# A change to a kernel

A Trainium2 kernel in raw Bass. Each change is traced through the code before it is run; then its result is given, and at the end why.

## The inputs

From the reference program:

~~~python
kernel_name = 'mk_prb_d1_jaxref_r8_a0e742'
~~~

The reference program's inputs, by name, type and shape:

~~~text
L0_attn_X: float32 [8, 256, 128]
L0_attn_W_q: float32 [128, 128]
L0_attn_W_k: float32 [128, 128]
L0_attn_W_v: float32 [128, 128]
L0_attn_b_q: float32 [128]
L0_attn_b_k: float32 [128]
L0_attn_b_v: float32 [128]
L0_ffn_Wqkv: float32 [6, 128, 3072]
L0_ffn_q_scale: float32 [6, 64]
L0_ffn_k_scale: float32 [6, 64]
L0_ffn_Wo: float32 [6, 1024, 128]
L0_ffn_ln_g: float32 [6, 128]
L0_ffn_ln_b: float32 [6, 128]
L0_ffn_W1: float32 [6, 128, 682]
L0_ffn_b1: float32 [6, 682]
L0_ffn_W2: float32 [6, 341, 128]
L0_ffn_b2: float32 [6, 128]
~~~

## The kernel

This version passes the check below. Parts that the changes do not touch are left out, as marked.

~~~python
from contextlib import ExitStack
import concourse.bass as bass
import numpy as np
from concourse import mybir
F32 = mybir.dt.float32
F32R = mybir.dt.float32r
BF16 = mybir.dt.bfloat16
ALU = mybir.AluOpType
ACT = mybir.ActivationFunctionType
AX = mybir.AxisListType
P = 128
SEQS, LEN = 8, 256
TILES = LEN // P
DEPTH, HEADS, DH, WIN = 6, 16, 64, 32
INNER = HEADS * DH
HD = DH // 2
PAIRS = HEADS // 2
HID = int(P * 4 * 2 / 3)
HCH = 3
HLAST = HID - 2 * P
STEPS = DEPTH * SEQS
CH = 512
CHH = CH // DH
QKV = 3 * INNER
WLOADS = 8
MASKED = -1.0e30
FIRST, LAST = 2, STEPS - 2
EPS = 1e-5
def nth(per, n, e):
    value = n * per + e
    if isinstance(value, int):
        return max(0, value)
    assert value.min_val > 0
    return value
def live(n):
    return not isinstance(n, int) or 0 <= n < STEPS
def program(nc, X, Wq, Wk, Wv, bq, bk, bv, Wqkv, q_scale, k_scale, Wo, ln_g, ln_b, W1, b1, W2, b2,
            rot_base, masks, ident_f, out):
    ctx = ExitStack()
    with ctx:
        def sb(name, cols, dt=F32):
            return ctx.enter_context(nc.sbuf_tensor(name, [P, cols], dt))
        def sem(name):
            return ctx.enter_context(nc.semaphore(name))
        ident = sb("ident", P)
        identh = sb("identh", P, BF16)
        identr = sb("identr", P, F32R)
        mask = sb("mask", 2 * 64, BF16)
        maskf = sb("maskf", 2 * 64)
        x_tok = sb("x_tok", SEQS * TILES * P)
        acc = sb("acc", SEQS * TILES * P)
        w_qkv = sb("w_qkv", 2 * QKV)
        w_o = sb("w_o", 2 * PAIRS * P)
        w_1 = sb("w_1", 2 * 2 * HID)
        w_2 = sb("w_2", 2 * HCH * P)
        b_1 = sb("b_1", 2 * 2 * HID)
        gain = sb("gain", DEPTH)
        shift = sb("shift", DEPTH)
        rbase = sb("rbase", 4 * TILES * DH)
        scales = sb("scales", 2 * DEPTH * DH)
        rtab = sb("rtab", DEPTH * 4 * TILES * DH)
        xin = sb("xin", TILES * P)
        xs = sb("xs", LEN)
        sq = sb("sq", 2 * CH)
        t1 = sb("t1", 2 * CH)
        t2 = sb("t2", 2 * CH)
        rot = sb("rot", TILES * 4 * CH)
        n2 = sb("n2", TILES * 2 * HEADS)
        n2c = sb("n2c", TILES * 2 * HEADS)
        rnorm = sb("rnorm", TILES * 2 * HEADS)
        minus_half = sb("minus_half", HEADS)
        eps = sb("eps", TILES)
        qz = sb("qz", PAIRS * 8 * 64)
        kt = sb("kt", PAIRS * (WIN + LEN))
        v = sb("v", TILES * INNER)
        vb = sb("vb", TILES * INNER)
        es = sb("es", 2 * CH)
        m8 = sb("m8", 2 * PAIRS, F32R)
        s8 = sb("s8", 2 * PAIRS)
# ... lines 80 to 84 left out
        stat = sb("stat", TILES * 6)
        mv = sb("mv", TILES * 2)
        ve = sb("ve", TILES)
        rstd = sb("rstd", TILES)
        xn = sb("xn", TILES * P)
        xg = sb("xg", LEN)
        gt = sb("gt", TILES * HID)
        am = sb("am", TILES * HID)
        ht = sb("ht", TILES * HCH * P)
        aw = sb("aw", 3 * P)
        abq = sb("abq", 2)
        abv = sb("abv", P)
        st0 = sb("st0", SEQS * TILES * 6)
        mv0 = sb("mv0", SEQS * TILES * 2)
        ve0 = sb("ve0", SEQS * TILES)
        rs0 = sb("rs0", SEQS * TILES)
        axin = sb("axin", LEN)
        ax = sb("ax", LEN)
        aq = sb("aq", LEN)
        ak = sb("ak", LEN)
        av = sb("av", 2 * LEN)
        am2 = sb("am2", TILES)
        ap_ = sb("ap_", TILES * LEN)
        as2 = sb("as2", TILES)
        ar2 = sb("ar2", TILES)
        apt = sb("apt", TILES * LEN)
        bank = [ctx.enter_context(nc.psum_tensor(f"bank{i}", [P, CH], F32)) for i in range(8)]
        pQ = bank[0:2]
        pT, pS, pP, pO, pF, pG = bank[2:8]
        pH = (pG, pF)
        pV = (pG, pG, pS, pO)
        s_const = sem("s_const")
        s_x = sem("s_x")
        s_w = sem("s_w")
        s_zero = sem("s_zero")
        s_rbase = sem("s_rbase")
        s_xready = sem("s_xready")
        s_xin = sem("s_xin")
        s_xt = sem("s_xt")
        s_xs = sem("s_xs")
        s_qk = sem("s_qk")
        s_vp = sem("s_vp")
        s_sq = sem("s_sq")
        s_t1 = sem("s_t1")
        s_rot = sem("s_rot")
        s_n2 = sem("s_n2")
        s_add = sem("s_add")
        s_n2c = sem("s_n2c")
        s_rn = sem("s_rn")
        s_qsc = sem("s_qsc")
# ... lines 135 to 178 left out
        s_out = sem("s_out")
        def layer(n):
            return n // SEQS
        def par(n):
            return (n // SEQS) % 2
        def tokens(t, n, T, k=1):
            return t[:, bass.ds((n % SEQS) * (TILES * P) + T * P, k * P)]
        def heads(a):
            return a.rearrange("p (h c) -> p h c", c=DH)
        def table(n, kind, T, half=None):
            off = layer(n) * (4 * TILES * DH) + (kind * TILES + T) * DH
            w = DH
            if half is not None:
                off, w = off + half * (DH // 2), DH // 2
            return rtab[:, bass.ds(off, w)].unsqueeze(1).to_broadcast([P, CHH, w])
        def over(a, k, w):
            return a.unsqueeze(2).to_broadcast([P, k, w])
# ... lines 196 to 200 left out
        def some(s):
            return not isinstance(s, int) or 0 <= s < SEQS
        block = ctx.enter_context(nc.Block())
        def chunk_of(i):
            return i * CH, (i if i < 4 else None)
        @block.sync
        def _(sp):
            sp.dma_start(acc[:, :].rearrange("p (s t c) -> p s t c", s=SEQS, t=TILES),
                         X.rearrange("s (t p) c -> p s t c", p=P)).then_inc(s_x, 16)
            for dst, src in ((ident[:, :], ident_f), (maskf[:, :], masks),
                             (rbase[:, :], rot_base),
                             (aw[:, 0:P], Wq), (aw[:, P:2 * P], Wk), (aw[:, 2 * P:3 * P], Wv),
                             (abq[:, 0:1], bq.rearrange("(p a) -> p a", a=1)),
                             (abq[:, 1:2], bk.rearrange("(p a) -> p a", a=1)),
                             (abv[:, :], bv.partition_broadcast(P)),
                             (scales[:, 0:DEPTH * DH], q_scale.rearrange("l c -> (l c)").partition_broadcast(P)),
                             (scales[:, DEPTH * DH:], k_scale.rearrange("l c -> (l c)").partition_broadcast(P)),
                             ):
                sp.dma_start(dst, src).then_inc(s_const, 16)
            for dst, src in ((gain, ln_g), (shift, ln_b)):
                sp.dma_start(dst[:, :], src.rearrange("l c -> c l"), allow_slow_non_contiguous=True)\
                  .then_inc(s_const, 16)
            def weights(l):
                p = l % 2
                sp.dma_start(w_qkv[:, bass.ds(p * QKV, QKV)], Wqkv[bass.ds(l * P, P), :]).then_inc(s_w, 16)
                sp.dma_start(w_o[:, bass.ds(p * PAIRS * P, PAIRS * P)].rearrange("p (a c) -> p a c", a=PAIRS),
                             Wo[bass.ds(l * INNER, INNER), :].rearrange("(a p) c -> p a c", p=P)).then_inc(s_w, 16)
                sp.dma_start(w_1[:, bass.ds(p * 2 * HID, 2 * HID)], W1[bass.ds(l * P, P), :]).then_inc(s_w, 16)
                for j in range(HCH):
                    rows = P if j < 2 else HLAST
                    sp.dma_start(w_2[0:rows, bass.ds(p * HCH * P + j * P, P)],
                                 W2[bass.ds(l * HID + j * P, rows), :]).then_inc(s_w, 16)
                sp.dma_start(w_2[HLAST:HLAST + 1, bass.ds(p * HCH * P + 2 * P, P)], b2[bass.ds(l, 1), :])\
                  .then_inc(s_w, 16)
                sp.dma_start(b_1[:, bass.ds(p * 2 * HID, 2 * HID)],
                             b1[bass.ds(l, 1), :].to_broadcast([P, 2 * HID])).then_inc(s_w, 16)
            weights(0)
            weights(1)
            def copy_v(n):
                sp.wait_ge(s_v, nth(4, n, 3))
                sp.dma_start(vb[WIN:P, 0:INNER], v[0:P - WIN, 0:INNER]).then_inc(s_vb0, 16)
                sp.wait_ge(s_ot, nth(4, n, 0))
                if isinstance(n, int) and n == 0:
                    sp.wait_ge(s_v, 4)
                sp.dma_start(vb[0:WIN, INNER:], v[P - WIN:P, 0:INNER]).then_inc(s_vb1, 16)
                sp.dma_start(vb[WIN:P, INNER:], v[0:P - WIN, INNER:]).then_inc(s_vb1, 16)
            sp.wait_ge(s_zero, 2)
            copy_v(0)
            with sp.Fori(1, SEQS) as n:
                copy_v(n)
            for l in range(1, DEPTH):
                for n in range(l * SEQS, l * SEQS + 3):
                    copy_v(n)
                if l < DEPTH - 1:
                    sp.wait_ge(s_xready, l * SEQS + SEQS)
                    weights(l + 1)
                with sp.Fori(l * SEQS + 3, (l + 1) * SEQS) as n:
                    copy_v(n)
            sp.wait_ge(s_fin, 1)
            sp.dma_start(out.rearrange("s (t p) c -> p s t c", p=P),
                         acc[:, :].rearrange("p (s t c) -> p s t c", s=SEQS, t=TILES)).then_inc(s_out, 16)
            sp.wait_ge(s_out, 16)
        NCONST = 13
        @block.gpsimd
        def _(pool):
            g = nc.gpsimd
            g.memset(minus_half[:, :], -0.5)
            g.memset(eps[:, :], EPS)
            g.memset(qz[:, :], 0.0)
            g.memset(kt[:, :], 0.0)
            g.memset(xs[:, :], 0.0)
            g.memset(xf[:, :], 0.0).then_inc(s_zero, 1)
            pool.wait_ge(s_l0, 2 * SEQS * TILES)
            g.tensor_scalar(ve0[:, :].unsqueeze(2), mv0[:, :].rearrange("p (k a) -> p k a", a=2)[:, :, 1:2],
                            EPS, 1.0, ALU.add, ALU.mult).then_inc(s_l0p, 1)
            pool.wait_ge(s_l0p, 1)
            g.tensor_tensor(rs0[:, :], ve0[:, :], minus_half[:, 0:SEQS * TILES], ALU.pow).then_inc(s_l0p, 1)
            pool.wait_ge(s_const, 16 * NCONST)
            rt = rtab[:, :].rearrange("p (l k t c) -> p l k t c", l=DEPTH, k=4, t=TILES)
            rb = rbase[:, :].rearrange("p (k t c) -> p k t c", k=4, t=TILES)
            sc = scales[:, :].rearrange("p (z l c) -> p z l c", z=2, l=DEPTH)
            for z in range(2):
                for T in range(TILES):
                    g.tensor_tensor(rt[:, :, 2 * z, T, :], sc[:, z],
                                    rb[:, 2 * z, T, :].unsqueeze(1).to_broadcast([P, DEPTH, DH]), ALU.mult)
                    for h in range(2):
                        last = g.tensor_tensor(
                            rt[:, :, 2 * z + 1, T, h * HD:(h + 1) * HD], sc[:, z, :, (1 - h) * HD:(2 - h) * HD],
                            rb[:, 2 * z + 1, T, h * HD:(h + 1) * HD].unsqueeze(1).to_broadcast([P, DEPTH, HD]),
                            ALU.mult)
            last.then_inc(s_rbase, 1)
            def add(n, T, m):
                i = 4 * T + m
                pool.wait_ge(s_rot, nth(8, n, i + 1))
                pool.wait_ge(s_qt, nth(8, n - 1, 4 * T + 4))
                b = (m % 2) * CH
                g.tensor_tensor(rot[:, i * CH:(i + 1) * CH], t1[:, b:b + CH], t2[:, b:b + CH], ALU.add)\
                 .then_inc(s_add, 1)
            def norms(n, T, k):
                w = slice((2 * T + k) * HEADS, (2 * T + k + 1) * HEADS)
                pool.wait_ge(s_n2c, nth(4, n, 2 * T + k + 1))
                if k:
                    pool.wait_ge(s_ksc, nth(4, n - 1, 2 * T + 2))
                g.tensor_tensor(rnorm[:, w], n2c[:, w], minus_half[:, :], ALU.pow).then_inc(s_rn, 1)
            def scale_q(n, T, m):
                pool.wait_ge(s_add, nth(8, n, 4 * T + m + 1))
                pool.wait_ge(s_rn, nth(4, n, 2 * T + 1))
                c = heads(rot[:, (4 * T + m) * CH:(4 * T + m + 1) * CH])
                r = rnorm[:, T * 2 * HEADS + m * CHH:T * 2 * HEADS + (m + 1) * CHH]
                g.tensor_tensor(c, c, over(r, CHH, DH), ALU.mult).then_inc(s_qsc, 1)
            def divide(n, u):
                pool.wait_ge(s_rec, nth(4, n, u + 1))
                e = heads(es[:, (u % 2) * CH:(u % 2 + 1) * CH])
                g.tensor_tensor(e, e, over(r8[:, (u % 2) * PAIRS:(u % 2 + 1) * PAIRS], PAIRS, DH), ALU.mult)\
                 .then_inc(s_p, 1)
            def rstd_(n):
                pool.wait_ge(s_mv, nth(2, n, 2))
                g.tensor_tensor(ve[:, :].unsqueeze(2), mv[:, :].rearrange("p (k a) -> p k a", a=2)[:, :, 1:2],
                                eps[:, :].unsqueeze(2), ALU.add).then_inc(s_ve, 1)
                pool.wait_ge(s_ve, nth(1, n, 1))
                g.tensor_tensor(rstd[:, :], ve[:, :], minus_half[:, 0:TILES], ALU.pow).then_inc(s_rstd, 1)
# ... lines 322 to 363 left out
        def _(act):
            a = nc.scalar
            act.wait_ge(s_const, 16 * NCONST)
            act.wait_ge(s_zero, 2)
            def first_copy_p(s):
                act.wait_ge(s_a["pt"], nth(1, s, 1))
                act.wait_ge(s_a["o"], nth(1, s - 1, 1))
                a.activation(apt[:, :], pP[:, :], ACT.Copy).then_inc(s_a["pte"], 1)
            def first_copy_x(s):
                act.wait_ge(s_a["t"], nth(1, s, 1))
                act.wait_ge(s_a["qkv"], nth(3, s - 1, 3))
                a.activation(ax[:, :], pT[:, 0:LEN], ACT.Copy).then_inc(s_a["x"], 1)
            def first_bias(s):
                act.wait_ge(s_a["qkv"], nth(3, s, 1))
                act.wait_ge(s_a["s"], nth(1, s - 1, 1))
                a.activation(aq[:, :], pQ[0][:, 0:LEN], ACT.Identity, bias=abq[:, 0:1]).then_inc(s_a["q"], 1)
                act.wait_ge(s_a["qkv"], nth(3, s, 2))
                a.activation(ak[:, :], pQ[1][:, 0:LEN], ACT.Identity, bias=abq[:, 1:2]).then_inc(s_a["k"], 1)
            def first_exps(s):
                act.wait_ge(s_a["neg"], nth(1, s, 1))
                act.wait_ge(s_a["pt"], nth(1, s - 1, 1))
                act.wait_ge(s_a["rec"], nth(1, s - 1, 1))
                for T in range(TILES):
                    a.activation(ap_[:, T * LEN:(T + 1) * LEN], pS[:, T * LEN:(T + 1) * LEN], ACT.Exp,
                                 scale=float(P) ** -0.5, bias=am2[:, T:T + 1],
                                 accum_out=as2[:, T:T + 1]).then_inc(s_a["exp"], 1)
            def first_attention(s):
                if some(s - 1):
                    first_copy_p(s - 1)
                if some(s + 1):
                    first_copy_x(s + 1)
                if some(s):
                    first_exps(s)
                if some(s + 1):
                    first_bias(s + 1)
            for s in (-1, 0, 1):
                first_attention(s)
            with act.Fori(2, SEQS - 1) as s:
                first_attention(s)
            for s in (SEQS - 1, SEQS):
                first_attention(s)
            def copy_in(n):
                act.wait_ge(s_xready, nth(1, n, 1))
                act.wait_ge(s_xt, nth(1, n - 1, 1))
                a.activation(xin[:, :], tokens(x_tok, n, 0, TILES), ACT.Copy).then_inc(s_xin, 1)
            def residual(n):
                act.wait_ge(s_mid, nth(2, n, 2))
                a.activation(tokens(x_tok, n, 0, TILES), xm[:, :], ACT.Copy).then_inc(s_res, 1)
            def shifted(n, T):
                act.wait_ge(s_xt, nth(1, n, 1))
                act.wait_ge(s_vp, nth(4, n - 1, 2 * T + 2))
                a.activation(xs[0:64, T * P:(T + 1) * P], pT[0:64, T * P:(T + 1) * P], ACT.Copy).then_inc(s_xs, 1)
                lo = max(1, T * P)
                a.activation(xs[64:P, lo:(T + 1) * P], pT[64:P, lo - 1:(T + 1) * P - 1], ACT.Copy)\
                 .then_inc(s_xs, 1)
            def square(n, T, m):
                i = 4 * T + m
                act.wait_ge(s_qk, nth(8, n, i + 1))
                act.wait_ge(s_n2, nth(8, n, i - 1))
                a.activation(sq[:, (m % 2) * CH:(m % 2 + 1) * CH], pQ[m % 2][:, :], ACT.Square).then_inc(s_sq, 1)
            def copy_v(n, T, c):
                act.wait_ge(s_vp, nth(4, n, 2 * T + c + 1))
                act.wait_ge(s_av, nth(4, n - 1, 2 * T + 1))
                act.wait_ge(s_vb1, nth(32, n - 1, 32))
                if T == 0:
                    act.wait_ge(s_vb0, nth(16, n - 1, 16))
                a.activation(v[:, T * INNER + c * CH:T * INNER + (c + 1) * CH], pV[2 * T + c][:, :], ACT.Copy)\
                 .then_inc(s_v, 1)
            def take_qk(n, T, g):
                act.wait_ge(s_qt, nth(8, n, 4 * T + g + 1))
                act.wait_ge(s_s, nth(4, n - 1, 2 if T == 0 and g < 2 else 4))
                pr = slice(4 * (g % 2), 4 * (g % 2) + 4)
                src = pT[:, :].rearrange("p (a w q) -> p a w q", a=4, w=4)
                if g < 2:
                    for h in range(2):
                        r = slice(64 * h, 64 * h + 64)
                        a.activation(qz5[r, pr, 4 * T:4 * T + 4, h, :], src[r], ACT.Copy).then_inc(s_qte, 1)
                else:
                    a.activation(kt3[:, pr, WIN + T * P:WIN + (T + 1) * P],
                                 pT[:, :].rearrange("p (a t) -> p a t", a=4), ACT.Copy).then_inc(s_qte, 1)
            def exps(n, u):
                act.wait_ge(s_sub, nth(4, n, u + 1))
                act.wait_ge(s_pt, nth(4, n, u - 1))
                a.activation(es[:, (u % 2) * CH:(u % 2 + 1) * CH], pS[:, :], ACT.Exp, scale=8.0)\
                 .then_inc(s_exp, 1)
            def take_p(n, u):
                act.wait_ge(s_pt, nth(4, n, u + 1))
                act.wait_ge(s_av, nth(4, n, u - 1))
                src = pP[:, :].rearrange("p (a s c) -> p a s c", a=4, s=2)
                for odd in range(2):
                    for s in range(2):
                        a.activation(pz4[64 * s:64 * s + 64, u % 2, odd::2, s, :],
                                     src[64 * odd:64 * odd + 64, :, s, :], ACT.Copy).then_inc(s_pte, 1)
            def take_o(n, u):
                T, al = u // 2, 1 - u % 2
                act.wait_ge(s_av, nth(4, n, u + 1))
                act.wait_ge(s_wo, nth(2, n - 1, T + 1))
                a.activation(ot6[:, :, T, :, al, :], pO[:, :].rearrange("p (a s q) -> p a s q", a=PAIRS, s=2),
                             ACT.Copy).then_inc(s_ot, 1)
            def shifted_f(n):
                act.wait_ge(s_f1, nth(1, n, 1))
                a.activation(xf[0:64, :], pF[0:64, 0:LEN], ACT.Copy).then_inc(s_xf, 1)
                a.activation(xf[64:P, 1:LEN], pF[64:P, 0:LEN - 1], ACT.Copy).then_inc(s_xf, 1)
            def gelu(n):
                act.wait_ge(s_gt, nth(2, n, 2))
                a.activation(gt[:, :], gt[:, :], ACT.Gelu).then_inc(s_gg, 1)
            def take_h(n):
                act.wait_ge(s_f5, nth(1, n, 1))
                for T in range(TILES):
                    o = T * HCH * P
                    a.activation(ht[:, o:o + 2 * P], pH[T][:, 0:2 * P], ACT.Copy).then_inc(s_ht, 1)
                    a.activation(ht[0:HLAST, o + 2 * P:o + 3 * P], pH[T][0:HLAST, 2 * P:3 * P], ACT.Copy)\
                     .then_inc(s_ht, 1)
            def iteration(n):
                nx, m = n + 1, n - 1
                if live(n):
                    copy_v(n, 1, 1)
                if live(nx):
                    shifted(nx, 0)
                if live(m):
                    take_p(m, 3)
                if live(nx):
                    shifted(nx, 1)
                    square(nx, 0, 0)
                if live(n):
                    exps(n, 0)
                if live(m):
                    take_o(m, 3)
                if live(m - 1):
                    take_h(m - 1)
                if live(nx):
                    square(nx, 0, 1)
                if live(n):
                    take_p(n, 0)
# ... lines 498 to 549 left out
            for n in range(-1, FIRST):
                iteration(n)
            with act.Fori(FIRST, LAST) as n:
                iteration(n)
            for n in range(LAST, STEPS + 2):
                iteration(n)
        @block.vector
        def _(dve):
            d = nc.vector
            d.memset(vb[:, :], 0.0)
            d.memset(pz[:, :], 0.0)
            d.memset(ht[:, :], 1.0)
            dve.wait_ge(s_const, 16 * NCONST)
            d.tensor_copy(identh[:, :], ident[:, :])
            d.tensor_copy(identr[:, :], ident[:, :])
            d.tensor_copy(mask[:, :], maskf[:, :]).then_inc(s_zero, 1)
            dve.wait_ge(s_x, 16)
            for k in range(SEQS * TILES):
                d.bn_stats(st0[:, k * 6:(k + 1) * 6], acc[:, k * P:(k + 1) * P]).then_inc(s_l0, 1)
            dve.wait_ge(s_l0, SEQS * TILES)
            for k in range(SEQS * TILES):
                d.bn_aggr(mv0[:, k * 2:(k + 1) * 2], st0[:, k * 6:(k + 1) * 6]).then_inc(s_l0, 1)
            dve.wait_ge(s_l0p, 2)
            for s in range(SEQS):
                for k in range(TILES * s, TILES * (s + 1)):
                    last = d.tensor_scalar(x_tok[:, k * P:(k + 1) * P], acc[:, k * P:(k + 1) * P],
                                           mv0[:, 2 * k:2 * k + 1], rs0[:, k:k + 1], ALU.subtract, ALU.mult)
                last.then_inc(s_xready, 1)
            def first_take_in(s):
                dve.wait_ge(s_xready, nth(1, s, 1))
                dve.wait_ge(s_a["t"], nth(1, s - 1, 1))
                d.tensor_copy(axin[:, :], x_tok[:, bass.ds(s * LEN, LEN)]).then_inc(s_a["xin"], 1)
            def first_maxima(s):
                dve.wait_ge(s_a["s"], nth(1, s, 1))
                dve.wait_ge(s_a["exp"], nth(2, s - 1, 2))
                d.tensor_reduce(am2[:, :], pS[:, :].rearrange("p (t k) -> p t k", t=TILES), op=ALU.max, axis=AX.X)\
                 .then_inc(s_a["max"], 1)
                dve.wait_ge(s_a["max"], nth(1, s, 1))
                d.tensor_scalar(am2[:, :], am2[:, :], -float(P) ** -0.5, None, ALU.mult).then_inc(s_a["neg"], 1)
            def first_bias(s):
                dve.wait_ge(s_a["qkv"], nth(3, s, 3))
                dve.wait_ge(s_a["o"], nth(1, s - 2, 1))
                d.tensor_tensor(av[:, bass.ds((s % 2) * LEN, LEN)].rearrange("p (t c) -> p t c", t=TILES),
                                pG[:, 0:LEN].rearrange("p (t c) -> p t c", t=TILES),
                                abv[:, :].unsqueeze(1).to_broadcast([P, TILES, P]), ALU.add).then_inc(s_a["v"], 1)
            def first_add(s):
                dve.wait_ge(s_a["rec"], nth(1, s, 1))
                dve.wait_ge(s_a["o"], nth(1, s, 1))
                for T in range(TILES):
                    o = acc[:, bass.ds(s * LEN + T * P, P)]
                    last = d.scalar_tensor_tensor(out=o, in0=pO[:, T * P:(T + 1) * P], scalar=ar2[:, T:T + 1],
                                                  in1=o, op0=ALU.mult, op1=ALU.add)
                last.then_inc(s_a["done"], 1)
            def first_reciprocals(s):
                dve.wait_ge(s_a["exp"], nth(2, s, 2))
                dve.wait_ge(s_a["done"], nth(1, s - 1, 1))
                d.reciprocal(ar2[:, :], as2[:, :]).then_inc(s_a["rec"], 1)
            def first_attention(s):
                if some(s):
                    first_maxima(s)
                if some(s + 2):
                    first_take_in(s + 2)
                if some(s + 1):
                    first_bias(s + 1)
                if some(s - 1):
                    first_add(s - 1)
                if some(s):
                    first_reciprocals(s)
            for s in (-2, -1, 0, 1):
                first_attention(s)
            with dve.Fori(2, SEQS - 2) as s:
                first_attention(s)
            for s in (SEQS - 2, SEQS - 1, SEQS):
                first_attention(s)
            dve.wait_ge(s_rbase, 1)
            def rotate(n, T, m):
                i, kind, b = 4 * T + m, 2 * (m // 2), (m % 2) * CH
                dve.wait_ge(s_sq, nth(8, n, i + 1))
                dve.wait_ge(s_add, nth(8, n, i - 1))
                src = heads(pQ[m % 2][:, :])
                d.tensor_tensor(heads(t1[:, b:b + CH]), src, table(n, kind, T), ALU.mult).then_inc(s_t1, 1)
                o2 = heads(t2[:, b:b + CH])
                d.tensor_tensor(o2[:, :, 0:HD], src[:, :, HD:], table(n, kind + 1, T, 0), ALU.mult)
                d.tensor_tensor(o2[:, :, HD:], src[:, :, 0:HD], table(n, kind + 1, T, 1), ALU.mult)\
                 .then_inc(s_rot, 1)
                d.tensor_reduce(n2[:, T * 2 * HEADS + m * CHH:T * 2 * HEADS + (m + 1) * CHH],
                                heads(sq[:, b:b + CH]), op=ALU.add, axis=AX.X).then_inc(s_n2, 1)
                if m % 2:
                    c = 2 * T + m // 2
                    w = slice(c * HEADS, (c + 1) * HEADS)
                    dve.wait_ge(s_n2, nth(8, n, i + 1))
                    dve.wait_ge(s_rn, nth(4, n - 1, c + 1))
                    d.tensor_scalar(n2c[:, w], n2[:, w], 1e-24, None, ALU.max).then_inc(s_n2c, 1)
            def scale_k(n, T, m):
                dve.wait_ge(s_add, nth(8, n, 4 * T + m + 1))
                dve.wait_ge(s_rn, nth(4, n, 2 * T + 2))
                c = heads(rot[:, (4 * T + m) * CH:(4 * T + m + 1) * CH])
                r = rnorm[:, T * 2 * HEADS + m * CHH:T * 2 * HEADS + (m + 1) * CHH]
                d.tensor_tensor(c, c, over(r, CHH, DH), ALU.mult).then_inc(s_ksc, 1)
            def maxima(n, u):
                dve.wait_ge(s_s, nth(4, n, u + 1))
                d.tensor_reduce(m8[:, (u % 2) * PAIRS:(u % 2 + 1) * PAIRS], heads(pS[:, :]), op=ALU.max, axis=AX.X,
                                negate=True).then_inc(s_max, 1)
            def sums(n, u):
                dve.wait_ge(s_exp, nth(4, n, u + 1))
                e = heads(es[:, (u % 2) * CH:(u % 2 + 1) * CH])
                s_, r_ = (t[:, (u % 2) * PAIRS:(u % 2 + 1) * PAIRS] for t in (s8, r8))
                d.tensor_reduce(s_, e, op=ALU.add, axis=AX.X).then_inc(s_sum, 1)
                dve.wait_ge(s_sum, nth(4, n, u + 1))
                d.reciprocal(r_, s_).then_inc(s_rec, 1)
            def middle(n, T):
                dve.wait_ge(s_wo, nth(2, n, T + 1))
                dve.wait_ge(s_f1, nth(1, n - 1, 1))
                dve.wait_ge(s_res, nth(1, n - 1, 1))
                d.tensor_tensor(xm[:, T * P:(T + 1) * P], pO[:, 0:P], tokens(x_tok, n, T), ALU.add)\
                 .then_inc(s_mid, 1)
            def stats(n):
                dve.wait_ge(s_f2, nth(1, n, 1))
                for T in range(TILES):
                    d.bn_stats(stat[:, T * 6:(T + 1) * 6], pF[:, T * P:(T + 1) * P]).then_inc(s_st, 1)
                dve.wait_ge(s_zero, 2)
                dve.wait_ge(s_st, nth(2, n, 2))
                for T in range(TILES):
                    d.bn_aggr(mv[:, T * 2:(T + 1) * 2], stat[:, T * 6:(T + 1) * 6]).then_inc(s_mv, 1)
            def normalise(n):
                dve.wait_ge(s_rstd, nth(1, n, 1))
                for T in range(TILES):
                    d.tensor_scalar(xn[:, T * P:(T + 1) * P], pF[:, T * P:(T + 1) * P], mv[:, 2 * T:2 * T + 1],
                                    rstd[:, T:T + 1], ALU.subtract, ALU.mult).then_inc(s_xn, 1)
            def affine(n):
                dve.wait_ge(s_f3, nth(1, n, 1))
                d.tensor_scalar(xg[:, :], pF[:, 0:LEN], gain[:, bass.ds(layer(n), 1)],
                                shift[:, bass.ds(layer(n), 1)], ALU.mult, ALU.add).then_inc(s_xg, 1)
            def bias_gate(n):
                dve.wait_ge(s_f4g, nth(1, n, 1))
                for T in range(TILES):
                    d.tensor_tensor(gt[:, T * HID:(T + 1) * HID], pH[T][:, 0:HID],
                                    b_1[:, bass.ds(par(n) * 2 * HID + HID, HID)], ALU.add).then_inc(s_gt, 1)
            def bias_hidden(n):
                dve.wait_ge(s_f4a, nth(1, n, 1))
                for T in range(TILES):
                    d.tensor_tensor(am[:, T * HID:(T + 1) * HID], pH[T][:, 0:HID],
                                    b_1[:, bass.ds(par(n) * 2 * HID, HID)], ALU.add).then_inc(s_am, 1)
            def gated(n):
                dve.wait_ge(s_gg, nth(1, n, 1))
                dve.wait_ge(s_am, nth(2, n, 2))
                d.tensor_tensor(am[:, :], am[:, :], gt[:, :], ALU.mult).then_inc(s_hm, 1)
            def finish(n):
                dve.wait_ge(s_f6, nth(1, n, 1))
                dve.wait_ge(s_res, nth(1, n, 1))
                for T in range(TILES):
                    o = tokens(x_tok, n, T)
                    last = d.tensor_tensor(o, pH[T][:, 0:P], o, ALU.add)
                last.then_inc(s_xready, 1)
            def iteration(n):
                nx, m = n + 1, n - 1
                if live(n):
                    rotate(n, 1, 3)
                    maxima(n, 0)
                if live(m - 1):
                    gated(m - 1)
                if live(nx):
                    rotate(nx, 0, 0)
                if live(n):
                    sums(n, 0)
                if live(n):
                    scale_k(n, 1, 2)
                if live(nx):
                    rotate(nx, 0, 1)
                if live(n):
                    scale_k(n, 1, 3)
                if live(m):
                    middle(m, 1)
# ... lines 723 to 767 left out
        def _(pe):
            t = nc.tensor
            def mm(o, l, r, start=True, stop=True):
                return t.matmul(o, l, r, start=start, stop=stop, skip_group_check=True)
            pe.wait_ge(s_const, 16 * NCONST)
            pe.wait_ge(s_zero, 2)
            def first_turn_p(s):
                pe.wait_ge(s_a["exp"], nth(2, s, 2))
                pe.wait_ge(s_a["pte"], nth(1, s - 1, 1))
                for k in range(TILES):
                    for T in range(TILES):
                        last = t.transpose(pP[:, (k * TILES + T) * P:(k * TILES + T + 1) * P],
                                           ap_[:, T * LEN + k * P:T * LEN + (k + 1) * P], ident[:, :])
                last.then_inc(s_a["pt"], 1)
            def first_turn_x(s):
                pe.wait_ge(s_a["xin"], nth(1, s, 1))
                pe.wait_ge(s_a["x"], nth(1, s - 1, 1))
                for T in range(TILES):
                    last = t.transpose(pT[:, T * P:(T + 1) * P], axin[:, T * P:(T + 1) * P], ident[:, :])
                last.then_inc(s_a["t"], 1)
            def first_scores(s):
                pe.wait_ge(s_a["q"], nth(1, s, 1))
                pe.wait_ge(s_a["k"], nth(1, s, 1))
                pe.wait_ge(s_a["exp"], nth(2, s - 1, 2))
                for T in range(TILES):
                    last = mm(pS[:, T * LEN:(T + 1) * LEN], aq[:, T * P:(T + 1) * P], ak[:, :])
                last.then_inc(s_a["s"], 1)
            def first_values(s):
                pe.wait_ge(s_a["pte"], nth(1, s, 1))
                pe.wait_ge(s_a["v"], nth(1, s, 1))
                pe.wait_ge(s_a["done"], nth(1, s - 1, 1))
                for T in range(TILES):
                    for k in range(TILES):
                        last = mm(pO[:, T * P:(T + 1) * P], apt[:, (k * TILES + T) * P:(k * TILES + T + 1) * P],
                                  av[:, bass.ds((s % 2) * LEN + k * P, P)], start=k == 0, stop=k == TILES - 1)
                last.then_inc(s_a["o"], 1)
            def first_project(s):
# ... lines 805 to 807 left out
                pe.wait_ge(s_a["v"], nth(1, s - 1, 1))
                mm(pQ[0][:, 0:LEN], aw[:, 0:P], ax[:, :]).then_inc(s_a["qkv"], 1)
                mm(pQ[1][:, 0:LEN], aw[:, P:2 * P], ax[:, :]).then_inc(s_a["qkv"], 1)
                for T in range(TILES):
                    last = mm(pG[:, T * P:(T + 1) * P], ax[:, T * P:(T + 1) * P], aw[:, 2 * P:3 * P])
                last.then_inc(s_a["qkv"], 1)
            def first_attention(s):
                if some(s - 1):
                    first_turn_p(s - 1)
                if some(s + 1):
                    first_turn_x(s + 1)
                if some(s):
                    first_scores(s)
                if some(s + 1):
                    first_project(s + 1)
                if some(s - 1):
                    first_values(s - 1)
            for s in (-1, 0, 1):
                first_attention(s)
            with pe.Fori(2, SEQS - 1) as s:
                first_attention(s)
            for s in (SEQS - 1, SEQS):
                first_attention(s)
            pe.wait_ge(s_a["done"], SEQS)
            pe.wait_ge(s_w, 2 * 16 * WLOADS)
            def take_in(n):
                pe.wait_ge(s_xin, nth(1, n, 1))
                pe.wait_ge(s_qte, nth(12, n - 1, 6))
                for T in range(TILES):
                    last = t.transpose(pT[:, T * P:(T + 1) * P], xin[:, T * P:(T + 1) * P], ident[:, :])
                last.then_inc(s_xt, 1)
            def project(n, T, i):
                pe.wait_ge(s_xs, nth(4, n, 2 * T + 2))
                if i == 0 and T == 0:
                    pe.wait_ge(s_w, layer(n) * (16 * WLOADS) + 16 * WLOADS)
                pe.wait_ge(s_rot, nth(8, n, 4 * T + i - 1))
                mm(pQ[i % 2][:, :], xs[:, T * P:(T + 1) * P], w_qkv[:, bass.ds(par(n) * QKV + i * CH, CH)])\
                    .then_inc(s_qk, 1)
            def project_v(n, T, c):
                pe.wait_ge(s_xs, nth(4, n, 2 * T + 2))
                if T == 0 and c == 0:
                    pe.wait_ge(s_xready, nth(1, n - 3, SEQS + 1))
                elif T == 0:
                    pe.wait_ge(s_v, nth(4, n, 1))
                elif c == 0:
                    pe.wait_ge(s_exp, nth(4, n - 1, 4))
                else:
                    pe.wait_ge(s_ot, nth(4, n - 1, 3))
                mm(pV[2 * T + c][:, :], xs[:, T * P:(T + 1) * P],
                   w_qkv[:, bass.ds(par(n) * QKV + 2 * INNER + c * CH, CH)]).then_inc(s_vp, 1)
            def turn_qk(n, T, g):
                if g < 2:
                    pe.wait_ge(s_qsc, nth(4, n, 2 * T + g + 1))
                else:
                    pe.wait_ge(s_ksc, nth(4, n, 2 * T + g - 1))
                if g == 0 and T == 0:
                    pe.wait_ge(s_qte, nth(12, n - 1, 12))
                elif g == 0:
                    pe.wait_ge(s_qte, nth(12, n, 6))
                    if live(n + 1):
                        pe.wait_ge(s_xs, nth(4, n + 1, 4))
                else:
                    pe.wait_ge(s_qte, nth(12, n, 6 * T + (2 * g if g < 3 else 5)))
                for k in range(4):
                    last = t.transpose(pT[:, k * P:(k + 1) * P],
                                       rot[:, (4 * T + g) * CH + k * P:(4 * T + g) * CH + (k + 1) * P], ident[:, :])
                last.then_inc(s_qt, 1)
            def scores(n, u):
                T, al = u // 2, 1 - u % 2
                pe.wait_ge(s_qte, nth(12, n, 6 * T + 6))
                if u == 0:
                    pe.wait_ge(s_v, nth(4, n, 3))
                else:
                    pe.wait_ge(s_exp, nth(4, n, u))
                first = int(T == 0 and al == 0)
                mm(pS[:, :], identh[:, :],
                   mask[:, first * 64:first * 64 + 64].unsqueeze(1).to_broadcast([P, PAIRS, 64]),
                   stop=False)
                for pair in range(PAIRS):
                    for s in range(2):
                        w = 4 * T + al + 2 * s
                        last = mm(pS[64 * s:64 * s + 64, pair * 64:pair * 64 + 64],
                                  qz[:, (pair * 8 + w) * 64:(pair * 8 + w) * 64 + 64],
                                  kt3[:, pair, WIN * w:WIN * w + 64], start=False, stop=pair == PAIRS - 1)
                last.then_inc(s_s, 1)
            def less_max(n, u):
                pe.wait_ge(s_max, nth(4, n, u + 1))
                mm(pS[:, :], identr[:, :], over(m8[:, (u % 2) * PAIRS:(u % 2 + 1) * PAIRS], PAIRS, 64), start=False)\
                    .then_inc(s_sub, 1)
            def turn_p(n, u):
                pe.wait_ge(s_p, nth(4, n, u + 1))
                pe.wait_ge(s_pte, nth(16, n, 4 * u))
                for k in range(4):
                    c = (u % 2) * CH + k * P
                    last = t.transpose(pP[:, k * P:(k + 1) * P], es[:, c:c + P], ident[:, :])
                last.then_inc(s_pt, 1)
            def values(n, u):
                T, al = u // 2, 1 - u % 2
                pe.wait_ge(s_pte, nth(16, n, 4 * u + 4))
                if al:
                    pe.wait_ge(s_v, nth(4, n, 2 * T + 2))
                elif T:
                    pe.wait_ge(s_vb1, nth(32, n, 32))
                else:
                    pe.wait_ge(s_vb0, nth(16, n, 16))
                if u < 3:
                    pe.wait_ge(s_ot, nth(4, n, u))
                elif live(n + 1):
                    pe.wait_ge(s_v, nth(4, n + 1, 4))
                else:
                    pe.wait_ge(s_ot, nth(4, n, 3))
                if al:
                    pe.wait_ge(s_mid, nth(2, n, T))
                src = v if al else vb
                for h in range(HEADS):
                    pair, hh = h // 2, h % 2
                    last = mm(pO[64 * hh:64 * hh + 64, pair * 64:pair * 64 + 64],
                              src[:, T * INNER + h * DH:T * INNER + (h + 1) * DH],
                              pz5[:, u % 2, pair, :, hh, :])
                last.then_inc(s_av, 1)
            def project_out(n, T):
                pe.wait_ge(s_ot, nth(4, n, 2 * T + 2))
                for pair in range(PAIRS):
                    last = mm(pO[:, 0:P], ot[:, pair * LEN + T * P:pair * LEN + (T + 1) * P],
                              w_o[:, bass.ds(par(n) * (PAIRS * P) + pair * P, P)],
                              start=pair == 0, stop=pair == PAIRS - 1)
                last.then_inc(s_wo, 1)
            def turn_to_pF(src, signal):
                for T in range(TILES):
                    last = t.transpose(pF[:, T * P:(T + 1) * P], src[:, T * P:(T + 1) * P], ident[:, :])
                last.then_inc(signal, 1)
            def turn_mid(n):
                pe.wait_ge(s_mid, nth(2, n, 2))
                pe.wait_ge(s_xready, nth(1, n - 1, SEQS + 1))
                turn_to_pF(xm, s_f1)
            def turn_shifted(n):
                pe.wait_ge(s_xf, nth(2, n, 2))
                turn_to_pF(xf, s_f2)
            def turn_normal(n):
                pe.wait_ge(s_xn, nth(2, n, 2))
                turn_to_pF(xn, s_f3)
            def hidden(n, half):
# ... lines 950 to 955 left out
                for T in range(TILES):
                    last = mm(pH[T][:, 0:HID], xg[:, T * P:(T + 1) * P],
                              w_1[:, bass.ds(par(n) * 2 * HID + half * HID, HID)])
                last.then_inc(s_f4g if half else s_f4a, 1)
            def turn_h(n):
                pe.wait_ge(s_hm, nth(1, n, 1))
                for T in range(TILES):
                    for j in range(HCH):
                        w = P if j < 2 else HLAST
                        c = T * HID + j * P
                        last = t.transpose(pH[T][0:w, j * P:(j + 1) * P], am[:, c:c + w], ident[:, :])
                last.then_inc(s_f5, 1)
            def down(n):
                pe.wait_ge(s_ht, nth(4, n, 4))
                for T in range(TILES):
                    for j in range(HCH):
                        k = P if j < 2 else HLAST + 1
                        c = (T * HCH + j) * P
                        last = mm(pH[T][:, 0:P], ht[0:k, c:c + P],
                                  w_2[0:k, bass.ds(par(n) * (HCH * P) + j * P, P)], start=j == 0, stop=j == HCH - 1)
                last.then_inc(s_f6, 1)
# ... lines 977 to 1087 left out
_INS = ["X", "W_q", "W_k", "W_v", "b_q", "b_k", "b_v"]
_FFN = ["Wqkv", "q_scale", "k_scale", "Wo", "ln_g", "ln_b", "W1", "b1", "W2", "b2"]
_FLAT = {"Wqkv": (DEPTH * P, QKV), "Wo": (DEPTH * INNER, P), "W1": (DEPTH * P, 2 * HID), "W2": (DEPTH * HID, P)}
def kernel(**inputs):
# ... lines 1092 to 1102 left out
    args = [nc.dram_tensor(n, a.shape, mybir.dt.from_np(a.dtype), kind="ExternalInput").ap()
            for n, a in arrays.items()]
    out = nc.dram_tensor("out", (SEQS, LEN, P), F32, kind="ExternalOutput").ap()
# ... lines 1106 to 1109 left out
~~~

## The check

Each version is built for the chip and then run in the instruction-level simulator with its race detector on. The run must end, and the outputs must be finite and agree with the reference within bounds. A version can fail by a data race, a semaphore race, a deadlock, NaN or inf, wrong values, a read of memory that it has not written, or a refusal by the build. The simulator fills memory that was never written with NaN and refuses most reads of bytes that still belong to an earlier tile. The race detector takes semaphore waits and drains, with what follows from them, as order. Queue order serves between TensorE's matmuls and transposes, except in the row-tile case below; on another engine it does not order a compute instruction's write after an earlier compute instruction's read, whatever the distance. It also counts as data races, when nothing orders them, two engines on one PSUM bank and 32-partition quadrant, reads included; two matmuls from different row tiles of one tiling mode into one bank and quadrant; and two Pool instructions in which different Q7 cores both read or both write the same 16 partitions, the cores being counted from each operand's start partition. A wait on an engine's compute instruction covers its earlier compute instructions. Most reads of SBUF or PSUM bytes last written under another tensor's name are refused, padding included.

## Change 1, to the kernel above

~~~diff
--- before.py
+++ after.py
@@ -22,7 +22,8 @@
 CH = 512
 CHH = CH // DH
 QKV = 3 * INNER
-WLOADS = 8
+WLOADS = 7
+WCH = QKV // CH
 MASKED = -1.0e30
 FIRST, LAST = 2, STEPS - 2
 EPS = 1e-5
@@ -49,7 +50,9 @@
         maskf = sb("maskf", 2 * 64)
         x_tok = sb("x_tok", SEQS * TILES * P)
         acc = sb("acc", SEQS * TILES * P)
-        w_qkv = sb("w_qkv", 2 * QKV)
+        w_new = sb("w_new", QKV)
+        w_hi = sb("w_hi", QKV, F32R)
+        w_lo = sb("w_lo", QKV, F32R)
         w_o = sb("w_o", 2 * PAIRS * P)
         w_1 = sb("w_1", 2 * 2 * HID)
         w_2 = sb("w_2", 2 * HCH * P)
@@ -60,7 +63,8 @@
         scales = sb("scales", 2 * DEPTH * DH)
         rtab = sb("rtab", DEPTH * 4 * TILES * DH)
         xin = sb("xin", TILES * P)
-        xs = sb("xs", LEN)
+        x_hi = sb("x_hi", LEN, F32R)
+        x_lo = sb("x_lo", LEN, F32R)
         sq = sb("sq", 2 * CH)
         t1 = sb("t1", 2 * CH)
         t2 = sb("t2", 2 * CH)
@@ -91,23 +95,28 @@
         gt = sb("gt", TILES * HID)
         am = sb("am", TILES * HID)
         ht = sb("ht", TILES * HCH * P)
-        aw = sb("aw", 3 * P)
+        place = 0
+        def early(cols):
+            nonlocal place
+            place += cols
+            return rot[:, place - cols:place]
+        aw = early(3 * P)
+        abv = early(P)
+        axin = early(LEN)
+        ax = early(LEN)
+        aq = early(LEN)
+        ak = early(LEN)
+        av = early(2 * LEN)
+        ap_ = early(TILES * LEN)
+        apt = early(TILES * LEN)
         abq = sb("abq", 2)
-        abv = sb("abv", P)
         st0 = sb("st0", SEQS * TILES * 6)
         mv0 = sb("mv0", SEQS * TILES * 2)
         ve0 = sb("ve0", SEQS * TILES)
         rs0 = sb("rs0", SEQS * TILES)
-        axin = sb("axin", LEN)
-        ax = sb("ax", LEN)
-        aq = sb("aq", LEN)
-        ak = sb("ak", LEN)
-        av = sb("av", 2 * LEN)
         am2 = sb("am2", TILES)
-        ap_ = sb("ap_", TILES * LEN)
         as2 = sb("as2", TILES)
         ar2 = sb("ar2", TILES)
-        apt = sb("apt", TILES * LEN)
         bank = [ctx.enter_context(nc.psum_tensor(f"bank{i}", [P, CH], F32)) for i in range(8)]
         pQ = bank[0:2]
         pT, pS, pP, pO, pF, pG = bank[2:8]
@@ -115,6 +124,9 @@
         pV = (pG, pG, pS, pO)
         s_const = sem("s_const")
         s_x = sem("s_x")
+        s_wq = sem("s_wq")
+        s_wh = sem("s_wh")
+        s_wl = sem("s_wl")
         s_w = sem("s_w")
         s_zero = sem("s_zero")
         s_rbase = sem("s_rbase")
@@ -122,6 +134,7 @@
         s_xin = sem("s_xin")
         s_xt = sem("s_xt")
         s_xs = sem("s_xs")
+        s_xl = sem("s_xl")
         s_qk = sem("s_qk")
         s_vp = sem("s_vp")
         s_sq = sem("s_sq")
@@ -222,7 +235,6 @@
                   .then_inc(s_const, 16)
             def weights(l):
                 p = l % 2
-                sp.dma_start(w_qkv[:, bass.ds(p * QKV, QKV)], Wqkv[bass.ds(l * P, P), :]).then_inc(s_w, 16)
                 sp.dma_start(w_o[:, bass.ds(p * PAIRS * P, PAIRS * P)].rearrange("p (a c) -> p a c", a=PAIRS),
                              Wo[bass.ds(l * INNER, INNER), :].rearrange("(a p) c -> p a c", p=P)).then_inc(s_w, 16)
                 sp.dma_start(w_1[:, bass.ds(p * 2 * HID, 2 * HID)], W1[bass.ds(l * P, P), :]).then_inc(s_w, 16)
@@ -234,8 +246,13 @@
                   .then_inc(s_w, 16)
                 sp.dma_start(b_1[:, bass.ds(p * 2 * HID, 2 * HID)],
                              b1[bass.ds(l, 1), :].to_broadcast([P, 2 * HID])).then_inc(s_w, 16)
+            def qkv_weights(l):
+                sp.wait_ge(s_wl, nth(WCH, l - 1, WCH))
+                sp.dma_start(w_new[:, :], Wqkv[l * P:(l + 1) * P, :]).then_inc(s_wq, 16)
+            qkv_weights(0)
             weights(0)
             weights(1)
+            qkv_weights(1)
             def copy_v(n):
                 sp.wait_ge(s_v, nth(4, n, 3))
                 sp.dma_start(vb[WIN:P, 0:INNER], v[0:P - WIN, 0:INNER]).then_inc(s_vb0, 16)
@@ -254,6 +271,7 @@
                 if l < DEPTH - 1:
                     sp.wait_ge(s_xready, l * SEQS + SEQS)
                     weights(l + 1)
+                    qkv_weights(l + 1)
                 with sp.Fori(l * SEQS + 3, (l + 1) * SEQS) as n:
                     copy_v(n)
             sp.wait_ge(s_fin, 1)
@@ -268,7 +286,6 @@
             g.memset(eps[:, :], EPS)
             g.memset(qz[:, :], 0.0)
             g.memset(kt[:, :], 0.0)
-            g.memset(xs[:, :], 0.0)
             g.memset(xf[:, :], 0.0).then_inc(s_zero, 1)
             pool.wait_ge(s_l0, 2 * SEQS * TILES)
             g.tensor_scalar(ve0[:, :].unsqueeze(2), mv0[:, :].rearrange("p (k a) -> p k a", a=2)[:, :, 1:2],
@@ -409,12 +426,27 @@
             def residual(n):
                 act.wait_ge(s_mid, nth(2, n, 2))
                 a.activation(tokens(x_tok, n, 0, TILES), xm[:, :], ACT.Copy).then_inc(s_res, 1)
+            def split_hi(n, chunks):
+                def body():
+                    act.wait_ge(s_wq, layer(n) * 16 + 16)
+                    if 0 in chunks:
+                        act.wait_ge(s_qk, nth(8, n - 1, 8))
+                    else:
+                        act.wait_ge(s_vp, nth(4, n - 1, 4))
+                    for c in chunks:
+                        a.activation(w_hi[:, c * CH:(c + 1) * CH], w_new[:, c * CH:(c + 1) * CH], ACT.Copy)\
+                         .then_inc(s_wh, 1)
+                if not isinstance(n, int):
+                    with act.If(n % SEQS == 0):
+                        body()
+                elif n % SEQS == 0:
+                    body()
             def shifted(n, T):
                 act.wait_ge(s_xt, nth(1, n, 1))
                 act.wait_ge(s_vp, nth(4, n - 1, 2 * T + 2))
-                a.activation(xs[0:64, T * P:(T + 1) * P], pT[0:64, T * P:(T + 1) * P], ACT.Copy).then_inc(s_xs, 1)
+                a.activation(x_hi[0:64, T * P:(T + 1) * P], pT[0:64, T * P:(T + 1) * P], ACT.Copy).then_inc(s_xs, 1)
                 lo = max(1, T * P)
-                a.activation(xs[64:P, lo:(T + 1) * P], pT[64:P, lo - 1:(T + 1) * P - 1], ACT.Copy)\
+                a.activation(x_hi[64:P, lo:(T + 1) * P], pT[64:P, lo - 1:(T + 1) * P - 1], ACT.Copy)\
                  .then_inc(s_xs, 1)
             def square(n, T, m):
                 i = 4 * T + m
@@ -484,7 +516,9 @@
                     take_p(m, 3)
                 if live(nx):
                     shifted(nx, 1)
+                    split_hi(nx, (0, 1, 2, 3))
                     square(nx, 0, 0)
+                    split_hi(nx, (4, 5))
                 if live(n):
                     exps(n, 0)
                 if live(m):
@@ -562,6 +596,8 @@
             dve.wait_ge(s_const, 16 * NCONST)
             d.tensor_copy(identh[:, :], ident[:, :])
             d.tensor_copy(identr[:, :], ident[:, :])
+            d.tensor_scalar(x_hi[:, 0:1], ident[:, 0:1], 0.0, None, ALU.mult)
+            d.tensor_scalar(x_lo[:, 0:1], ident[:, 0:1], 0.0, None, ALU.mult)
             d.tensor_copy(mask[:, :], maskf[:, :]).then_inc(s_zero, 1)
             dve.wait_ge(s_x, 16)
             for k in range(SEQS * TILES):
@@ -622,6 +658,27 @@
             for s in (SEQS - 2, SEQS - 1, SEQS):
                 first_attention(s)
             dve.wait_ge(s_rbase, 1)
+            def split_lo(n, chunks):
+                def body():
+                    for c in chunks:
+                        dve.wait_ge(s_zero, 2)
+                        dve.wait_ge(s_wh, layer(n) * WCH + c + 1)
+                        w = slice(c * CH, (c + 1) * CH)
+                        d.tensor_tensor(w_lo[:, w], w_new[:, w], w_hi[:, w].bitcast(F32), ALU.subtract)\
+                         .then_inc(s_wl, 1)
+                if not isinstance(n, int):
+                    with dve.If(n % SEQS == 0):
+                        body()
+                elif n % SEQS == 0:
+                    body()
+            def rest(n, T):
+                dve.wait_ge(s_xs, nth(4, n, 2 * T + 2))
+                w = slice(T * P, (T + 1) * P)
+                d.tensor_tensor(x_lo[0:64, w], pT[0:64, w], x_hi[0:64, w].bitcast(F32), ALU.subtract)\
+                 .then_inc(s_xl, 1)
+                lo = max(1, T * P)
+                d.tensor_tensor(x_lo[64:P, lo:(T + 1) * P], pT[64:P, lo - 1:(T + 1) * P - 1],
+                                x_hi[64:P, lo:(T + 1) * P].bitcast(F32), ALU.subtract).then_inc(s_xl, 1)
             def rotate(n, T, m):
                 i, kind, b = 4 * T + m, 2 * (m // 2), (m % 2) * CH
                 dve.wait_ge(s_sq, nth(8, n, i + 1))
@@ -709,7 +766,11 @@
                 if live(m - 1):
                     gated(m - 1)
                 if live(nx):
+                    rest(nx, 0)
+                    rest(nx, 1)
+                    split_lo(nx, (0, 1, 2, 3))
                     rotate(nx, 0, 0)
+                    split_lo(nx, (4, 5))
                 if live(n):
                     sums(n, 0)
                 if live(n):
@@ -836,15 +897,21 @@
                 for T in range(TILES):
                     last = t.transpose(pT[:, T * P:(T + 1) * P], xin[:, T * P:(T + 1) * P], ident[:, :])
                 last.then_inc(s_xt, 1)
+            def product(o, T, c):
+                x, w = slice(T * P, (T + 1) * P), slice(c * CH, (c + 1) * CH)
+                mm(o[:, :], x_hi[:, x], w_hi[:, w], stop=False)
+                mm(o[:, :], x_hi[:, x], w_lo[:, w], start=False, stop=False)
+                return mm(o[:, :], x_lo[:, x], w_hi[:, w], start=False)
             def project(n, T, i):
-                pe.wait_ge(s_xs, nth(4, n, 2 * T + 2))
-                if i == 0 and T == 0:
-                    pe.wait_ge(s_w, layer(n) * (16 * WLOADS) + 16 * WLOADS)
+                pe.wait_ge(s_xl, nth(4, n, 2 * T + 2))
+                if T == 0:
+                    pe.wait_ge(s_wl, layer(n) * WCH + i + 1)
                 pe.wait_ge(s_rot, nth(8, n, 4 * T + i - 1))
-                mm(pQ[i % 2][:, :], xs[:, T * P:(T + 1) * P], w_qkv[:, bass.ds(par(n) * QKV + i * CH, CH)])\
-                    .then_inc(s_qk, 1)
+                product(pQ[i % 2], T, i).then_inc(s_qk, 1)
             def project_v(n, T, c):
-                pe.wait_ge(s_xs, nth(4, n, 2 * T + 2))
+                pe.wait_ge(s_xl, nth(4, n, 2 * T + 2))
+                if T == 0:
+                    pe.wait_ge(s_wl, layer(n) * WCH + 4 + c + 1)
                 if T == 0 and c == 0:
                     pe.wait_ge(s_xready, nth(1, n - 3, SEQS + 1))
                 elif T == 0:
@@ -853,8 +920,7 @@
                     pe.wait_ge(s_exp, nth(4, n - 1, 4))
                 else:
                     pe.wait_ge(s_ot, nth(4, n - 1, 3))
-                mm(pV[2 * T + c][:, :], xs[:, T * P:(T + 1) * P],
-                   w_qkv[:, bass.ds(par(n) * QKV + 2 * INNER + c * CH, CH)]).then_inc(s_vp, 1)
+                product(pV[2 * T + c], T, 4 + c).then_inc(s_vp, 1)
             def turn_qk(n, T, g):
                 if g < 2:
                     pe.wait_ge(s_qsc, nth(4, n, 2 * T + g + 1))
@@ -865,7 +931,7 @@
                 elif g == 0:
                     pe.wait_ge(s_qte, nth(12, n, 6))
                     if live(n + 1):
-                        pe.wait_ge(s_xs, nth(4, n + 1, 4))
+                        pe.wait_ge(s_xl, nth(4, n + 1, 4))
                 else:
                     pe.wait_ge(s_qte, nth(12, n, 6 * T + (2 * g if g < 3 else 5)))
                 for k in range(4):
@@ -926,6 +992,8 @@
                               pz5[:, u % 2, pair, :, hh, :])
                 last.then_inc(s_av, 1)
             def project_out(n, T):
+                if T == 0:
+                    pe.wait_ge(s_w, layer(n) * (16 * WLOADS) + 16 * WLOADS)
                 pe.wait_ge(s_ot, nth(4, n, 2 * T + 2))
                 for pair in range(PAIRS):
                     last = mm(pO[:, 0:P], ot[:, pair * LEN + T * P:pair * LEN + (T + 1) * P],
~~~

### Trace

1. The diff in order:
- `WLOADS` goes 8 to 7; `WCH` = 3072/512 = 6.
- `w_qkv` gives way to `w_new` (F32), `w_hi` and `w_lo` (F32R). `xs` gives way to `x_hi` and `x_lo` (F32R).
- `aw`, `abv`, `axin`, `ax`, `aq`, `ak`, `av`, `ap_`, `apt` become slices of `rot`.
- New semaphores: `s_wq`, `s_wh`, `s_wl`, `s_xl`.
- SP: the QKV load leaves `weights` for `qkv_weights`, which waits on `s_wl`.
- Pool: the memset of `xs` goes.
- ACT: `split_hi` is added; `shifted` writes `x_hi`.
- DVE: zeros for column 0 of `x_hi` and `x_lo`; `split_lo` and `rest` are added. `rest` reads bank `pT`.
- PE: `product` runs three F32R matmuls. Waits move from `s_xs` to `s_xl`, `s_wl` waits are added, and the `s_w` wait moves to `project_out`.

2. Load counts. `weights` now issues `w_o`, `w_1`, three `w_2` rows, `b2` and `b1`, which makes 7. The PE wait of 2*16*7 = 224 equals two calls. Layer 5 waits for 6*112 = 672, the total of six calls. The counts agree.

3. Overlay size. 384 + 128 + 4*256 + 512 + 512 + 512 = 3072 columns, against 4096 in `rot`. It fits. Net SBUF growth is +9216 - 6144 + 512 - 256 - 3072 = 256 columns, or 1 KiB. The visible tensors, with estimates for the omitted ones from their uses, come to about 203.5 thousand bytes. That is below about 208 KiB (212,992), so no space fault shows.

4. Does Pool's first write to `rot` race with layer-0 reads? `add(0,0,0)` waits for `s_rot` at 1. That DVE instruction follows `s_sq`, then `s_qk`, then PE's `pe.wait_ge(s_a["done"], SEQS)`. The last `first_add` waits for `s_a["o"]` = 8, which covers the PE reads of `apt` and `av`. Earlier PE reads of `ax`, `aq`, `ak` and `ap_` are covered as well. DVE's read of `abv` signals `s_a["v"]`, on which `first_values` waits. That chain orders the reuse.

5. Who writes column 0 of the shifted half? `shifted(n,0)` starts at `lo = 1` on partitions 64 to 127. DVE multiplies `ident[:, 0:1]` by 0.0 into `x_hi` and `x_lo` before `s_zero` rises. ACT and PE both wait for `s_zero` at 2. The ident values are finite, so the result is 0. These bytes are written.

6. Are the new weights ordered? Layer 0: SP's wait is nth(6,-1,6) = 0, so the load raises `s_wq` to 16, which `split_hi(0)` awaits. ACT then raises `s_wh` to 1..4 and later 5, 6. DVE waits for c+1 and raises `s_wl`; PE `project` waits for i+1 and `project_v` for 5 and 6. For layer 1, SP waits for `s_wl` 6 before overwriting `w_new`; n=8 waits for `s_wq` 32, and `s_qk` 64 or `s_vp` 32 before overwriting `w_hi`. `split_lo` follows through `s_wh` (7..12), so earlier PE reads of `w_lo` are covered too. Values are correct: hi·hi + hi·lo + lo·hi in one accumulation, with start only on the first matmul.

7. Operands. `rest` takes one PSUM input and one SBUF input, F32 through bitcast, with matching start partitions 0 or 64. That suits DVE, which may take one tensor input from PSUM. The F32R outputs are 4 bytes wide. Each matmul output has 512 columns and stays in one bank.

8. `rest` is a new engine on bank `pT`. Can it meet ACT's reads there? The ACT order in `iteration(-1)`, with nx = 0, n = -1 and m = -2 not live, is `shifted(0,0)`, `shifted(0,1)`, `split_hi(0,(0,1,2,3))`. `shifted(0,0)` raises `s_xs` to 1 and 2. `shifted(0,1)` waits for `s_xt` >= 1, already met, and for `s_vp` >= nth(4,-1,4) = 0. It then reads `pT[0:64, 128:256]` and `pT[64:128, 127:255]`, raising `s_xs` to 3 and 4.

9. The DVE order in `iteration(-1)`: `rotate(n,1,3)`, `maxima(n,0)` and `gated` are not live, so `rest(0,0)` is the first printed work. It executes `dve.wait_ge(s_xs, nth(4, 0, 2))`, that is >= 2, and reads `pT[0:64, 0:128]` and then `pT[64:128, 0:127]`. At value 2 ACT is free to start its T=1 reads. Both engines then read one bank in quadrants 0 and 1, and next in 2 and 3.

10. Does another wait separate them? `shifted` contains no wait on `s_xl`. `rest(0,0)` does not wait for `s_xs` 4; only `rest(0,1)` does, and it comes after. PE's `s_xl` waits hold back PE alone. Disjoint columns give no protection: the Trainium skill's PSUM page states that two engines on the same bank and quadrant collide, reads against reads included, and that colliding readers mostly get wrong data.

11. A middle trip, nx = 10: `rest(10,0)` waits for `s_xs` >= 42, while ACT's `shifted(10,1)` waits for `s_xt` 11 and `s_vp` 40. The pair has no direct edge here either. Other waits ahead of it, `maxima(9,0)` for instance, may shift the timing, but the first trip has none. The last trip, nx = 47, has the same form (190 against `s_vp` 188).

12. PE against `rest`: `turn_qk(n,1,0)` waits for `s_xl` 4(n+1)+4 before overwriting `pT`, and n+1's transposes precede the `s_xs` increments. That pair is ordered. Whether this longer wait, behind `maxima(n,0)`, can close a cycle depends on PE's omitted iteration order. No cycle follows from the printed lines.

13. Weighing: counts, space, the overlay and the weight handover hold. The unordered reads of `pT` by ACT `shifted(0,1)` and DVE `rest(0,0)` arise in the first pipeline trip on every schedule, as no wait orders them. A hang through the omitted PE order is only possible, and would come later. The forecast is a data race reported as a PSUM bank conflict on `pT`.

Verdict before the run: it fails with a data race (chance of passing: 6 in 100).

### Result

The version failed with a data race.

~~~text
PsumBankConflict: PSUM bank conflict (core 0): DVE READ(bank2) and the earlier Activation READ(bank2) both use PSUM bank 2, partitions 0-31, and nothing orders them: the earlier instruction is Activation instruction #52 and engine DVE is only synchronized with Activation instructions through #51.
Prior Instruction I-782 : ACT Activation wait:S[s_vp]>=0 out=[dt.float32r@x_hi_set+128:[[256, 64], [1, 128]]] in=[dt.float32@bank2_set+128:[[512, 64], [1, 128]], 0, 1, 0] func=ActivationFunctionType.Copy  update:S[s_xs]++1
Current Instruction I-1846 : DVE TensorTensor wait:S[s_xs]>=2 out=[dt.float32r@x_lo_set:[[256, 64], [1, 128]]] in=[dt.float32@bank2_set:[[512, 64], [1, 128]], dt.float32@x_hi_set:[[256, 64], [1, 128]]] op=AluOpType.subtract  update:S[s_xl]++1
~~~

## Trying a fix

Steps 8 to 10 found this: I-1846 is `rest(0, 0)`, released at `s_xs` 2, and I-782 is the first read of `shifted(0, 1)`, Activation instruction #52, in bank 2. The repair must make DVE wait for all four `s_xs` increments before either half reads `pT`.

~~~diff
--- before.py
+++ after.py
@@ -673,5 +673,5 @@
                     body()
             def rest(n, T):
-                dve.wait_ge(s_xs, nth(4, n, 2 * T + 2))
+                dve.wait_ge(s_xs, nth(4, n, 4))
                 w = slice(T * P, (T + 1) * P)
                 d.tensor_tensor(x_lo[0:64, w], pT[0:64, w], x_hi[0:64, w].bitcast(F32), ALU.subtract)\
~~~

At `s_xs` 4(n+1) both `shifted` calls have finished, so DVE reads `pT` alone; PE overwrites it only after `s_xl` or work behind `rest`. `rest(n, 1)` already needed that count next in queue, so no wait cycle is added. Counts and space stay unchanged. The remaining risk is a fault hidden behind the first: the left-out PE order between `turn_qk(n, 1, 0)` and `scores(n, 0)`, or another handover. The printed lines make a pass likely. Chance of passing: 83 in 100.

The patched version passed the check.

The run confirms that waiting for all four increments removes the conflict and that the hang left open does not arise; no chip ran it. The patch cures the fault and gives up the overlap of `rest(n, 0)` with `shifted(n, 1)`. The try says the repair "must make DVE wait for all four": by the printed lines, an ACT wait for `s_xl` at nth(4, n, 2) before the T=1 copies would order that pair too; untested. The try's "so no wait cycle is added" does not follow from its reason: `project(n, 0, i)` on PE waits for the increments of `rest(n, 0)` alone, and between its two `shifted` calls ACT may wait for PE in `take_p`. Whether that closes a cycle depends on the left-out PE order; only the passing run shows that it does not.

## Why change 1 failed

The check and the Trainium skill's PSUM page give one rule: two engines on one bank and 32-partition quadrant collide, reads included, whatever the columns. Before the change only ACT read `pT` between the transposes of a sequence and PE's next write there, and ACT's queue kept its copies apart.

A chip would be harmed too if the reads overlap: colliding readers mostly get wrong data. ACT can start its next copy just as DVE is released, so overlap is likely.

The trace in hindsight. Steps 8 to 10 decided it, and they name the pair that the check reported.

Step 5 is loose in "before `s_zero` rises": Pool also increments `s_zero` and may bring it to 1 earlier. The zeroing precedes DVE's own increment, and the waits for 2 cover it.

Step 3's total rested on estimates for left-out tensors, and step 12 left a hang open on PE's left-out order. The patched version keeps the overlay and the weight handover, and its pass settles both doubts for itself, space included.

To carry over. When a second engine gains a read of a PSUM bank, check that waits order it, in one direction or the other, with every access of the first engine to any column of that bank and quadrant, not only after the write of the data it needs.
